# First mean pass of the GNN kernel: the segment scan reads the turned rows from PSUM, with two alternating turn banks

A Trainium2 kernel in raw Bass, reviewed for correctness before it was run.

## The reference

~~~python
import numpy as np
import jax
import jax.numpy as jnp
def _softmax(x, axis=-1):
    return jax.nn.softmax(x, axis=axis)
def _gelu(x):
    return jax.nn.gelu(x, approximate=True)
def _silu(x):
    return jax.nn.silu(x)
def _sigmoid(x):
    return jax.nn.sigmoid(x)
def _layernorm(x, axis=-1, eps=1e-05):
    m = jnp.mean(x, axis=axis, keepdims=True)
    v = jnp.var(x, axis=axis, keepdims=True)
    return (x - m) / jnp.sqrt(v + eps)
def _scatter_add(tgt, idx, src, axis=0):
    return tgt.at[idx].add(src)
def _segment_sum(src, seg, n):
    return jax.ops.segment_sum(src, seg, n)
kernel_name = 'mk_gnn_resnorm_d2_gnn_r32_5162a4'
def setup_inputs(seed: int=0):
    np.random.seed(seed)
    _w = jnp.asarray
    def _rec_inputs():
        import jax
        import jax.numpy as jnp
        _gk = jax.random.key(seed)
        x = -0.000202 + 1 * jax.random.normal(jax.random.fold_in(_gk, 1), (50000, 128), jnp.float32)
        src = jax.random.randint(jax.random.fold_in(_gk, 2), (25000,), 0, 50000, jnp.int32)
        dst = jnp.minimum((50000 * jax.random.uniform(jax.random.fold_in(_gk, 3), (25000,)) ** 2.0).astype(jnp.int32), 49999)
        _o = jnp.argsort(dst, stable=True)
        src = src[_o]
        dst = dst[_o]
        edge_attr_128 = -8.16379e-05 + 0.999858 * jax.random.normal(jax.random.fold_in(_gk, 11), (25000, 128), jnp.float32)
        return (x, src, dst, edge_attr_128)
    x, src, dst, edge_attr_128 = _rec_inputs()
    def _L0_gnn_setup():
        import jax, jax.numpy as jnp
        import numpy as np
        N_NODES = 50000
        N_EDGES = 25000
        D_IN = 128
        D_HID = 128
        D_OUT = 128
        def _sage_conv(x, src, dst, Wl, bl, Wr):
            msg = x[src]
            summed = jax.ops.segment_sum(msg, dst, num_segments=N_NODES)
            cnt = jax.ops.segment_sum(jnp.ones((src.shape[0],), x.dtype), dst, num_segments=N_NODES)
            mean = summed / jnp.maximum(cnt, 1.0)[:, None]
            return mean @ Wl.T + bl + x @ Wr.T
        key = jax.random.key(seed)
        ks = jax.random.split(key, 12)
        x = jax.random.normal(ks[0], (N_NODES, D_IN), dtype=jnp.float32)
        edge_index = jax.random.randint(ks[1], (2, N_EDGES), 0, N_NODES, dtype=jnp.int64)
        def lin(k, fan_in, fan_out):
            s = 1.0 / np.sqrt(fan_in)
            return jax.random.uniform(k, (fan_out, fan_in), jnp.float32, -s, s)
        dims = [(D_IN, D_HID), (D_HID, D_HID), (D_HID, D_OUT)]
        params = {}
        ki = 2
        for i, (fi, fo) in enumerate(dims):
            params[f'Wl{i}'] = lin(ks[ki], fi, fo)
            ki += 1
            params[f'bl{i}'] = jnp.zeros((fo,), jnp.float32)
            params[f'Wr{i}'] = lin(ks[ki], fi, fo)
            ki += 1
        return {'x': x, 'edge_index': edge_index, **params}
    _L0_gnn_all = _L0_gnn_setup()
    _L0_gnn_in = {k: v for k, v in _L0_gnn_all.items() if k in ('Wl0', 'bl0', 'Wr0', 'Wl1', 'bl1', 'Wr1', 'Wl2', 'bl2', 'Wr2')}
    del _L0_gnn_all
    def _L1_gnn_setup():
        import jax, jax.numpy as jnp
        import numpy as np
        N, E, DIM = (50000, 25000, 128)
        H, EH, HD = (8, 8, 16)
        key = jax.random.key(seed)
        ks = jax.random.split(key, 10)
        s = 0.05
        return {'x': jax.random.normal(ks[0], (N, DIM), jnp.float32), 'edges': jax.random.normal(ks[1], (E, DIM), jnp.float32), 'Wq': jax.random.normal(ks[2], (DIM, DIM), jnp.float32) * s, 'Wk': jax.random.normal(ks[3], (DIM, DIM), jnp.float32) * s, 'Wv': jax.random.normal(ks[4], (DIM, EH * HD), jnp.float32) * s, 'Wek': jax.random.normal(ks[5], (DIM, DIM), jnp.float32) * s, 'Wev': jax.random.normal(ks[6], (DIM, EH * HD), jnp.float32) * s, 'W_exp': jax.random.normal(ks[7], (H, EH), jnp.float32) * s, 'W_out': jax.random.normal(ks[8], (EH * HD, DIM), jnp.float32) * s, 'edge_index': jax.random.randint(ks[9], (2, E), 0, N, jnp.int64)}
    _L1_gnn_all = _L1_gnn_setup()
    _L1_gnn_in = {k: v for k, v in _L1_gnn_all.items() if k in ('Wq', 'Wk', 'Wv', 'Wek', 'Wev', 'W_exp', 'W_out')}
    del _L1_gnn_all
    return {'x': x, 'src': src, 'dst': dst, 'edge_attr_128': edge_attr_128, 'L0_gnn_Wl0': _L0_gnn_in['Wl0'], 'L0_gnn_bl0': _L0_gnn_in['bl0'], 'L0_gnn_Wr0': _L0_gnn_in['Wr0'], 'L0_gnn_Wl1': _L0_gnn_in['Wl1'], 'L0_gnn_bl1': _L0_gnn_in['bl1'], 'L0_gnn_Wr1': _L0_gnn_in['Wr1'], 'L0_gnn_Wl2': _L0_gnn_in['Wl2'], 'L0_gnn_bl2': _L0_gnn_in['bl2'], 'L0_gnn_Wr2': _L0_gnn_in['Wr2'], 'L1_gnn_Wq': _L1_gnn_in['Wq'], 'L1_gnn_Wk': _L1_gnn_in['Wk'], 'L1_gnn_Wv': _L1_gnn_in['Wv'], 'L1_gnn_Wek': _L1_gnn_in['Wek'], 'L1_gnn_Wev': _L1_gnn_in['Wev'], 'L1_gnn_W_exp': _L1_gnn_in['W_exp'], 'L1_gnn_W_out': _L1_gnn_in['W_out']}
def reference(x, src, dst, edge_attr_128, L0_gnn_Wl0, L0_gnn_bl0, L0_gnn_Wr0, L0_gnn_Wl1, L0_gnn_bl1, L0_gnn_Wr1, L0_gnn_Wl2, L0_gnn_bl2, L0_gnn_Wr2, L1_gnn_Wq, L1_gnn_Wk, L1_gnn_Wv, L1_gnn_Wek, L1_gnn_Wev, L1_gnn_W_exp, L1_gnn_W_out):
    import jax
    import jax.numpy as jnp
    def _L0_gnn_ref(x, edge_index, Wl0, bl0, Wr0, Wl1, bl1, Wr1, Wl2, bl2, Wr2):
        import jax, jax.numpy as jnp
        import numpy as np
        N_NODES = 50000
        N_EDGES = 25000
        D_IN = 128
        D_HID = 128
        D_OUT = 128
        def _sage_conv(x, src, dst, Wl, bl, Wr):
            msg = x[src]
            summed = jax.ops.segment_sum(msg, dst, num_segments=N_NODES)
            cnt = jax.ops.segment_sum(jnp.ones((src.shape[0],), x.dtype), dst, num_segments=N_NODES)
            mean = summed / jnp.maximum(cnt, 1.0)[:, None]
            return mean @ Wl.T + bl + x @ Wr.T
        src, dst = (edge_index[0], edge_index[1])
        h = _sage_conv(x, src, dst, Wl0, bl0, Wr0)
        h = jax.nn.relu(h)
        h = _sage_conv(h, src, dst, Wl1, bl1, Wr1)
        h = jax.nn.relu(h)
        h = _sage_conv(h, src, dst, Wl2, bl2, Wr2)
        return h
    def _L1_gnn_ref(x, edges, Wq, Wk, Wv, Wek, Wev, W_exp, W_out, edge_index):
        import jax, jax.numpy as jnp
        import numpy as np
        N, E, DIM = (50000, 25000, 128)
        H, EH, HD = (8, 8, 16)
        n = x.shape[0]
        scale = HD ** (-0.5)
        src, dst = (edge_index[0], edge_index[1])
        q = (x @ Wq).reshape(n, H, HD)[src]
        k = (x @ Wk).reshape(n, H, HD)[dst]
        v_nodes = (x @ Wv).reshape(n, EH, HD)
        v = v_nodes[dst]
        ek = (edges @ Wek).reshape(-1, H, HD)
        ev = (edges @ Wev).reshape(-1, EH, HD)
        attn = jnp.einsum('ehd,ehd->eh', q, (k + ek) * scale)
        attn = attn @ W_exp
        mx = jax.ops.segment_max(attn, src, num_segments=n)
        ex = jnp.exp(attn - mx[src])
        denom = jax.ops.segment_sum(ex, src, num_segments=n)
        attn = ex / denom[src]
        out_e = attn[:, :, None] * (v + ev)
        agg = jax.ops.segment_sum(out_e, src, num_segments=n)
        out = (v_nodes - agg).reshape(n, EH * HD) @ W_out
        return out
    edge_index = jnp.stack([src, dst])
    x = _layernorm(x + _L0_gnn_ref(x, edge_index, L0_gnn_Wl0, L0_gnn_bl0, L0_gnn_Wr0, L0_gnn_Wl1, L0_gnn_bl1, L0_gnn_Wr1, L0_gnn_Wl2, L0_gnn_bl2, L0_gnn_Wr2), axis=-1)
    x = _layernorm(x + _L1_gnn_ref(x, edge_attr_128, L1_gnn_Wq, L1_gnn_Wk, L1_gnn_Wv, L1_gnn_Wek, L1_gnn_Wev, L1_gnn_W_exp, L1_gnn_W_out, edge_index), axis=-1)
    return x
_drawn_inputs = setup_inputs
def setup_inputs(seed=0):
    import zlib
    import numpy as np
    out = dict(_drawn_inputs(seed))
    spreads = {'L0_gnn_bl0': (0.0, 0.428), 'L0_gnn_bl1': (0.0, 0.1), 'L0_gnn_bl2': (0.0, 0.1)}
    factors = {'L1_gnn_Wq': 8.0, 'L1_gnn_Wk': 8.0, 'L1_gnn_Wek': 8.0, 'L1_gnn_W_exp': 8.0}
    for name, (base, spread) in spreads.items():
        noise = np.random.default_rng([zlib.crc32(name.encode()), seed]).standard_normal(out[name].shape)
        drawn = base * np.exp(spread * noise) if base else spread * noise
        out[name] = jnp.asarray(drawn.astype(out[name].dtype))
    for name, factor in factors.items():
        out[name] = (out[name] * factor).astype(out[name].dtype)
    return out
~~~

## The kernel before

This version passed the check below.

Parts that the change does not touch are left out, as marked.

~~~python
from contextlib import ExitStack
import concourse.bass as bass
from concourse import mybir
F32 = mybir.dt.float32
I32 = mybir.dt.int32
BF16 = mybir.dt.bfloat16
ALU = mybir.AluOpType
ACT = mybir.ActivationFunctionType
P = 128
TPC = 4
CH = P * TPC
U = 8
BLOCK = 4
MARKS = 8
MARK_TILES = 200
LAG = 6
LINE = 256
SORT = P * LINE
LOGN = SORT.bit_length() - 1
EPS = 1e-5
RESET = -1e38
FAR = float(1 << 20)
class At:
    def __init__(self, phase, j, u, last=False, per=U):
        self.phase, self.j, self.u, self.last, self.per = phase, j, u, last, per
    def index(self):
        return self.j * self.per + self.u
    def slot(self, n):
# ... lines 29 to 39 left out
class Signal:
    def __init__(self, semaphore, name, buffers, by, phases, credit=None):
        self.n = buffers if by % 16 == 0 else 1
        self.sems = [semaphore(f"{name}{i}") for i in range(self.n)]
# ... lines 44 to 85 left out
def take(ap, start, n):
    return ap[start:start + n] if isinstance(start, int) else ap[bass.ds(start, n)]
def take_cols(ap, start, n):
    return ap[:, start:start + n] if isinstance(start, int) else ap[:, bass.ds(start, n)]
def by_tile(ap):
    return ap.rearrange("p (t d) -> p t d", t=TPC)
def gnn_kernel(nc, x, src, dst, ea, Wl0, bl0, Wr0, Wl1, bl1, Wr1, Wl2, bl2, Wr2,
               Wq, Wk, Wv, Wek, Wev, Wexp, Wout, out):
    N, D = x.shape
    E = src.shape[0]
    H = Wexp.shape[0]
    HD = D // H
    NC = -(-E // CH)
    NN = -(-N // CH)
    EP = NC * CH
    HALF = N // 2
    MARK_ROWS = E // MARK_TILES
    WIDE = 256
    COLS = -(-(N + 1) // WIDE)
# ... lines 105 to 107 left out
    def dram(name, shape, dt=F32):
        return nc.dram_tensor(name, shape, dt, kind="Internal").ap()
# ... lines 110 to 116 left out
    with ExitStack() as ctx:
        def sb(name, shape, dt=F32):
            return ctx.enter_context(nc.sbuf_tensor(name, shape, dt))
        def sem(name):
            return ctx.enter_context(nc.semaphore(name))
        bank = [ctx.enter_context(nc.psum_tensor(f"bank{i}", [P, CH], F32)) for i in range(8)]
# ... lines 123 to 135 left out
        ones3 = sb("ones3", [3, P], BF16)
        hsrc = sb("hsrc", [P, EP])
        carved = [0]
        def part(shape, dt=F32):
            n = 1
            for k in shape:
                n *= k
            ap = hsrc[:, carved[0]:carved[0] + n]
            carved[0] += n
            names = " ".join("abcd"[:len(shape)])
# ... lines 146 to 152 left out
        V = [part([2, LINE]) for _ in range(2)]
# ... lines 154 to 175 left out
        XN = sb("XN", [P, U, TPC, D])
# ... lines 177 to 195 left out
        GX = sb("GX", [P, U, TPC, D])
# ... lines 197 to 199 left out
        idx_d = sb("idx_d", [P, U, TPC], I32)
        flag = sb("flag", [P, 4, CH], BF16)
        h0, h1, h2 = (sb(f"h{i}", [P, 2, CH]) for i in range(3))
        seg = sb("seg", [P, 2, CH])
        prod = sb("prod", [P, 4, TPC, D])
        res = sb("res", [P, 3, TPC, D])
# ... lines 206 to 223 left out
        PL = part([U, 3, TPC, D])
        carved[0] = 0
        GP = part([U, TPC, D])
        GD = part([U, TPC, D])
# ... lines 228 to 241 left out
        W_FILES = [Wl0, Wr0, Wl1, Wr1, Wl2, Wr2, Wv, Wout, Wq, Wk, Wek, Wev]
        T_L, T_R, T_V, T_OUT, T_NOUT = (0, 2, 4), (1, 3, 5), 6, 7, 8
        V_SRC_A, V_DST_A, V_PUT_A, V_ID_B, V_SRC_B, V_PUT_B, V_HIGH_B, V_INV, V_HIGH_A = range(9)
        VALUE_BANK = (5, 0, 1, 2, 3, 4, 0, 1, 5)
        VALUE_AFTER = (0, 0, 0, 0, 0, 0, 2, 3, 1)
        CONST = 10
# ... lines 248 to 282 left out
        LOOK = [("mean0", NC), ("dst", NC)]
# ... lines 284 to 286 left out
        MEANS = [(f"mean{i}", NC) for i in range(3)]
        CHAIN = [("dense", NN), ("dst", NC)]
        NODES = [("dense", NN), ("attend", NN)]
        NORM = [("dense", NN), ("dst", NC), ("attend", 3 * NC)]
        DST, ATT, REST = [("dst", NC)], [("attend", NC)], [("rest", NC)]
        ATT2, ATT3 = [("attend", 2 * NC)], [("attend", 3 * NC)]
        POOLED = [*MEANS, ("dst", NC)]
        idx_ready = signal("idx_ready", U, 1, POOLED + ATT)
        put_ready = signal("put_ready", U, 1, DST + REST)
        gathered = signal("gathered", U, 64, MEANS + DST + ATT, 0)
        m_turned = signal("m_turned", 2, 1, MEANS)
        m_h = signal("m_h", 2, 1, MEANS)
        m_seg = signal("m_seg", 2, 1, MEANS)
        m_prod = signal("m_prod", 2, 1, MEANS)
        m_scaled = signal("m_scaled", 2, 1, MEANS)
# ... lines 302 to 312 left out
        n_log, n_rstd = signal("n_log", 2, 1, NORM), signal("n_rstd", 2, 1, NORM)
        n_done = signal("n_done", 2, 1, [("dense", NN), ("dst", NC), ("attend", NC)])
        x_out = signal("x_out", 4, 16, [("dense", NN), ("attend", 3 * NC)])
        put_done = signal("put_done", 4, 64, DST + REST, 0)
        put_free = signal("put_free", 4, 1, DST + REST)
        ea_got = signal("ea_got", U, 64, ATT, 0)
        dst_got = signal("dst_got", U, 64, ATT, 0)
        n_shift, n_node = signal("n_shift", 1, 1, ATT2), signal("n_node", 1, 1, ATT2)
        a_turned, a_kept = signal("a_turned", 1, 1, ATT3), signal("a_kept", 1, 1, ATT3)
        f_turned, f_kept = signal("f_turned", 1, 1, ATT2), signal("f_kept", 1, 1, ATT2)
        a_qk_psum, a_v_psum = signal("a_qk_psum", 1, 1, ATT), signal("a_v_psum", 1, 1, ATT)
        a_k, a_v = signal("a_k", 1, 1, ATT), signal("a_v", 1, 1, ATT)
        a_qk = signal("a_qk", 1, 1, ATT)
        a_logit = signal("a_logit", 1, 1, ATT)
        a_carry = signal("a_carry", 1, 1, ATT)
        a_max = signal("a_max", 2, 1, ATT)
        a_step1 = signal("a_step1", 1, 1, ATT)
        a_dmax = signal("a_dmax", 1, 1, ATT)
        a_exp = signal("a_exp", 1, 1, ATT)
        a_den = signal("a_den", 2, 1, ATT)
        a_wv = signal("a_wv", 1, 1, ATT)
        a_num = signal("a_num", 2, 1, ATT)
        a_rlog, a_rden = signal("a_rlog", 1, 1, ATT), signal("a_rden", 1, 1, ATT)
        a_agg = signal("a_agg", 2, 1, ATT)
        def norm_slot(c):
            return c.slot(3 if c.phase == "attend" else 2)
        def norm_rows(c):
            return by_tile(bank[6 if c.u % 3 else 7][:, :]) if c.phase == "attend" else res[:, norm_slot(c), :, :]
        def normed_by(c):
            if c.phase != "attend":
                return n_done, c, 2
            if c.u % 3 == 0:
                return n_done, c.chunk(3), 1
            return n_node, c.chunk(3).item(2, c.u % 3 - 1), 2
        def wait_normed(eng, c):
            sig, what, _ = normed_by(c)
            eng.wait_ge(sig.of(what), sig.after(what))
        def wait_norm_slot(eng, c):
            sig, what, ago = normed_by(c)
            eng.wait_ge(sig.of(what), sig.after(what, ago))
        def hold(eng, name):
            eng.sem_inc(held[name], 1)
        def file_rows(table, rows, c):
            return take(table, rows - CH if c.last else c.index() * CH, CH).rearrange("(q t) d -> q t d", t=TPC)
        def sorted_rows(table, c):
            return take(table, c.index() * CH, CH).rearrange("(t q) d -> q t d", q=P)
        def on_all(row, c):
            return take(row, c.index() * CH, CH).rearrange("(a n) -> a n", a=1).to_broadcast([P, CH])
        def first(f):
            return lambda c: f(At("dense", c.j, c.u))
        def second(f):
            return lambda c: f(c.later("dense", NC))
        plan = []
        for k in range(1, LOGN + 1):
            if k > 8:
                plan.append(("turn", 0))
            for b in range(k - 1, -1, -1):
                if k > 8 and b == 7:
                    plan.append(("turn", 0))
                plan.append(("compare", 1 << (b - 8 if b > 7 else b)))
            if k < LOGN:
                plan.append(("flip", k))
        block = ctx.enter_context(nc.Block())
        @block.sync
        def _(sp):
            for s in signals:
                for one in s.sems:
                    if s.credit:
                        sp.sem_inc(one, s.credit * s.by)
            sp.sem_inc(go, 1)
            sp.wait_ge(pad_ready, 2)
            whole = E // LINE
            most = whole // 16 * 16
            for w, row in enumerate((dst, src)):
                sp.dma_start(kin[0:most, w, :], row[0:most * LINE].rearrange("(p f) -> p f", f=LINE)).then_inc(keys_loaded, 16)
                sp.dma_start(kin[most:whole, w, :], row[most * LINE:whole * LINE].rearrange("(p f) -> p f", f=LINE)).then_inc(keys_loaded, 16)
                sp.dma_start(kin[whole:whole + 1, w, 0:E - whole * LINE], row[whole * LINE:E].rearrange("(a f) -> a f", a=1)).then_inc(keys_loaded, 16)
            sp.dma_start(mark_dst[0:MARK_ROWS, :], dst.rearrange("(p f) -> p f", f=MARK_TILES)).then_inc(mark_loaded, 16)
            for i, w in enumerate(W_FILES):
                sp.dma_start(wraw[:, i, :], w).then_inc(w_loaded, 16)
            for h in range(H):
# ... lines 394 to 431 left out
            def flag_load(c):
                sig = m_seg if c.phase != "attend" else a_step1
                sp.wait_ge(sig.of(c), sig.after(c, 4))
                hold(sp, "sp")
                sp.dma_start(flag[:, c.slot(4), :], on_all(reset_row if c.phase == "attend" else same_row, c)).then_inc(flag_in.of(c), 16)
            def prod_store(c):
                sp.wait_ge(m_scaled.of(c), m_scaled.after(c))
                hold(sp, "sp")
                sp.dma_start(sorted_rows(prod_table[int(c.phase[-1])], c), prod[:, c.slot(4), :, :]).then_inc(m_stored.of(c), 16)
            run(sp, "mean0", [(LAG + 3, flag_load), (2, low_load), (LAG, prod_store)], NC)
            look_done.end(sp, "mean0")
            run(sp, "mean1", [(6, flag_load), (8, first(x_load)), (1, prod_store), (0, first(x_store))], NC)
            run(sp, "mean2", [(6, flag_load), (8, second(x_load)), (1, prod_store), (0, second(x_store))], NC)
# ... lines 445 to 482 left out
        def _(pool):
# ... lines 484 to 501 left out
            def stage(c, signal_, *copies):
                first, count = c.slot(U), BLOCK if not isinstance(c.j, int) else min(BLOCK, NC - c.index())
                for to, cols in copies:
                    last = pool.tensor_copy(to[:, first:first + BLOCK, :].rearrange("p c t -> p (c t)"),
                                            take_cols(cols, c.index() * TPC, BLOCK * TPC))
                last.then_inc(signal_.of(c), count)
            def block_of(f):
# ... lines 509 to 514 left out
            def mean_stage(c):
                end = c.ahead(BLOCK - 1)
                pool.wait_ge(m_turned.of(end), m_turned.after(end, U))
                if c.phase == "mean1":
                    more = BLOCK - 1 if not isinstance(c.j, int) else min(BLOCK, NC - c.index()) - 1
                    pool.wait_ge(look_done.of(c), look_done.after(At("mean0", c.j, c.u + more)))
                stage(c, idx_ready, (idx_a, col_i[:, V_SRC_A, :] if c.phase == "mean0" else lookup[:, :]))
            def mean_gather(c):
                pool.wait_ge(idx_ready.of(c), idx_ready.after(c))
                pool.wait_ge(m_turned.of(c), m_turned.after(c, U))
                hold(pool, "pool")
                gather(GX, x if c.phase == "mean0" else prod_table[int(c.phase[-1]) - 1], idx_a, c, gathered)
            for i in range(3):
                if i:
# ... lines 529 to 543 left out
            def put(c):
                pool.wait_ge(put_ready.of(c), put_ready.after(c))
                if c.phase == "dst":
                    if isinstance(c.j, int) and c.index() == 0:
                        x_out.end(pool, "dense")
                    pool.wait_ge(n_done.of(c), n_done.after(c))
                    table, rows = xp, normed[:, c.slot(4), :, :]
                else:
                    pool.wait_ge(x_in.of(c), x_in.after(c))
                    table, rows = out, XN[:, c.slot(U), :, :]
                hold(pool, "pool")
                for t in range(TPC):
                    pool.indirect_dma_start(table,
                                            bass.IndirectOffsetOnAxis(ap=idx_b[:, c.slot(U), t:t + 1], axis=0),
                                            rows[:, t, :], None,
                                            bounds_check=N - 1, oob_is_err=False).then_inc(put_done.of(c), 16)
            def settle(c):
                pool.wait_ge(put_done.of(c), put_done.after(c))
                hold(pool, "pool")
                pool.sem_inc(put_free.of(c), 1)
            m_turned.end(pool, "mean2")
            run(pool, "dst", [(8, block_of(dst_stage)), (7, dst_gather), (2, block_of(put_stage)), (1, put),
                              (0, settle)], NC)
# ... lines 567 to 587 left out
        def _(pe):
# ... lines 589 to 635 left out
            mark(MARK_TILES)
            pe.wait_ge(cols_ready, 1)
            def rows_turned(rows, c):
                pe.wait_ge(t_kept.of(c), t_kept.after(c, 1))
                for t in range(TPC):
                    last = turn_in(bank[0][:, t * P:(t + 1) * P], rows[:, c.slot(U), t, 0:D])
                last.then_inc(t_done.of(c), 1)
            def chain_t(c):
                if c.phase == "dst":
                    pe.wait_ge(gathered.of(c), gathered.after(c))
                    rows_turned(GX, c)
                else:
                    pe.wait_ge(x_in.of(c), x_in.after(c))
                    rows_turned(XN, c)
            def layer(i, c, psum, before, kept_before, done, kept):
                pe.wait_ge(kept_before.of(c), kept_before.after(c))
                pe.wait_ge(kept.of(c), kept.after(c, 1))
                dst_phase = c.phase == "dst"
                last = pe.matmul(psum[:, :], wt[:, T_R[i], :], before[:, c.slot(2), :], start=True, stop=not dst_phase)
                if dst_phase:
                    pe.wait_ge(pl_in.of(c), pl_in.after(c))
                    for t in range(TPC):
                        last = pe.matmul(psum[:, t * P:(t + 1) * P], PL[:, c.slot(U), i, t, :], ident[:, :],
                                         start=False, stop=t == TPC - 1)
                last.then_inc(done.of(c), 1)
            def chain_1(c):
                layer(0, c, bank[1], h0, t_kept, u1_done, u1_kept)
            def chain_2(c):
                layer(1, c, bank[2], h1, u1_kept, u2_done, u2_kept)
            def chain_y(c):
                pe.wait_ge(u2_kept.of(c), u2_kept.after(c))
                pe.wait_ge(added.of(c), added.free(c))
                y = bank[6 + c.slot(2)]
                pe.matmul(y[:, :], ones3[:, :], b2row[:, :, :].rearrange("k t d -> k (t d)"), start=True, stop=False)
                for t in range(TPC):
                    last = pe.matmul(y[:, t * P:(t + 1) * P], h2[:, c.slot(2), t * P:(t + 1) * P], wt[:, T_R[2], :],
                                     start=False, stop=t == TPC - 1)
                last.then_inc(y_done.of(c), 1)
            def mean_turn(c):
                pe.wait_ge(gathered.of(c), gathered.after(c))
                pe.wait_ge(m_h.of(c), m_h.after(c, 1))
                psum = bank[5]
                if c.phase == "mean0":
                    for t in range(TPC):
                        last = turn_in(psum[:, t * P:(t + 1) * P], GX[:, c.slot(U), t, 0:D])
                else:
                    i = int(c.phase[-1]) - 1
                    pe.matmul(psum[:, :], wt[:, T_R[i], :], take_cols(hsrc, c.index() * CH, CH), start=True, stop=False)
                    for t in range(TPC):
                        last = pe.matmul(psum[:, t * P:(t + 1) * P], GX[:, c.slot(U), t, 0:D], ident[:, :],
                                         start=False, stop=t == TPC - 1)
                last.then_inc(m_turned.of(c), 1)
            def mean_prod(c):
                pe.wait_ge(m_seg.of(c), m_seg.after(c))
                pe.wait_ge(m_scaled.of(c), m_scaled.free(c))
                for t in range(TPC):
                    last = pe.matmul(bank[3 + c.slot(2)][:, t * P:(t + 1) * P], seg[:, c.slot(2), t * P:(t + 1) * P],
                                     wt[:, T_L[int(c.phase[-1])], :], start=True, stop=True)
                last.then_inc(m_prod.of(c), 1)
            def table_sums():
                pe.wait_ge(marks_in, 1)
                pe.matmul(bank[2][:, 0:COLS + 1], last_row[:, :], marks_sum[:, 1, :], start=True, stop=True).then_inc(marks_turned, 1)
                pe.wait_ge(marks_in, 2)
                pe.matmul(bank[0][:, 0:COLS], above[:, :], marks_g[:, 0, :], start=True, stop=True)
                pe.matmul(bank[1][:, 0:COLS], above[:, :], marks_g[:, 1, :], start=True, stop=False)
                pe.matmul(bank[1][:, 0:COLS], corner[:, :], marks_g[:, 0, :], start=False, stop=True).then_inc(marks_turned, 1)
                pe.wait_ge(table_ready, 1)
            def look_banks(c):
                return ((0, 1), (2, 6))[c.slot(2)] if c.phase == "mean0" else (3, 4)
            def look_up(c):
                pe.wait_ge(look_hot.of(c), look_hot.after(c))
                pe.wait_ge(look_done.of(c), look_done.after(c, 2 if c.phase == "mean0" else 1))
                if c.phase == "mean0":
                    pairs = [(hot[:, c.slot(2), a, :], node_table[:, a, b, :]) for a in range(2) for b in range(2)]
                else:
                    pairs = [(hot[:, c.slot(2), 0, :], dst_table[:, b, :]) for b in range(2)]
                width = COLS if c.phase == "mean0" else WIDE
                for t in range(TPC):
                    to = bank[look_banks(c)[t // 2]][:, t % 2 * width:(t % 2 + 1) * width]
                    for k, (rows, table) in enumerate(pairs):
                        last = pe.matmul(to, rows[:, t * P:(t + 1) * P], table, start=k == 0, stop=k == len(pairs) - 1)
                last.then_inc(look_sum.of(c), 1)
            for i in range(3):
                if i == 0:
                    run(pe, "mean0", [(LAG + 1, mean_turn), (0, look_up), (LAG, mean_prod)], NC, middle=table_sums)
                    look_done.end(pe, "mean0")
                else:
                    dense = first if i == 1 else second
                    run(pe, f"mean{i}", [(1, mean_prod), (3, mean_turn), (4, dense(chain_t)), (3, dense(chain_1)),
                                         (2, dense(chain_2)), (1, dense(chain_y))], NC)
                m_h.end(pe, f"mean{i}")
            m_scaled.end(pe, "mean2")
            run(pe, "dst", [(9, look_up), (4, chain_t), (3, chain_1), (2, chain_2), (1, chain_y)], NC)
            added.end(pe, "dst")
            look_done.end(pe, "dst")
            def att_turn(i):
                rows, sig = ((GX, ea_got), (GP, gathered), (GD, dst_got))[i]
                def f(c):
                    item = c.item(3, i)
                    pe.wait_ge(sig.of(c), sig.after(c))
                    pe.wait_ge(a_kept.of(item), a_kept.free(item))
                    for t in range(TPC):
                        last = turn_in(bank[0][:, t * P:(t + 1) * P], rows[:, c.slot(U), t, 0:D])
                    last.then_inc(a_turned.of(item), 1)
                return f
# ... lines 741 to 784 left out
            run(pe, "attend", [(0, att_y), (2, att_turn(1)), (1, node_turn(0)), (2, att_turn(2)), (1, node_turn(1)),
                                (0, node_y(0)), (2, att_qkv), (0, node_y(1)), (3, att_turn(0)), (2, att_logit)], NC)
        @block.scalar
        def _(act):
            act.preload_act_table_set("natural_log_exp_and_others")
            act.wait_ge(go, 1)
            act.wait_ge(pool_const, CONST)
            act.wait_ge(mark_ready, 1)
            for f in range(MARK_TILES):
                if f >= MARKS:
                    act.wait_ge(mark_used, f - MARKS + 1)
                act.activation(mark_a[0:MARK_ROWS, f % MARKS, :], count[0:MARK_ROWS, :], ACT.Sign, bias=mark_bias[0:MARK_ROWS, 0, f:f + 1])
                act.activation(mark_b[0:MARK_ROWS, f % MARKS, 0:COLS], count[0:MARK_ROWS, 0:COLS], ACT.Sign,
                               bias=mark_bias[0:MARK_ROWS, 1, f:f + 1]).then_inc(mark_made, 1)
            act.wait_ge(cols_ready, 1)
            act.wait_ge(rows_out, 64)
            def keep_t(c):
                act.wait_ge(t_done.of(c), t_done.after(c))
                act.wait_ge(u1_done.of(c), u1_done.free(c))
                act.activation(h0[:, c.slot(2), :], bank[0][:, :], ACT.Copy).then_inc(t_kept.of(c), 1)
            def keep_1(c):
                act.wait_ge(u1_done.of(c), u1_done.after(c))
                act.wait_ge(u2_done.of(c), u2_done.free(c))
                act.activation(h1[:, c.slot(2), :], bank[1][:, :], ACT.Relu, bias=bcol[:, 0:1]).then_inc(u1_kept.of(c), 1)
            def keep_2(c):
                act.wait_ge(u2_done.of(c), u2_done.after(c))
                act.wait_ge(y_done.of(c), y_done.free(c))
                act.activation(h2[:, c.slot(2), :], bank[2][:, :], ACT.Relu, bias=bcol[:, 1:2]).then_inc(u2_kept.of(c), 1)
            def inverse_root(c):
                s = norm_slot(c)
                act.wait_ge(n_aggr.of(c), n_aggr.after(c))
                act.activation(logv[:, s, :], mv[:, s, :, 1], ACT.Ln, bias=eps[:, 0:1]).then_inc(n_log.of(c), 1)
                act.wait_ge(n_log.of(c), n_log.after(c))
                wait_norm_slot(act, c)
                act.activation(rstd[:, s, :], logv[:, s, :], ACT.Exp, scale=-0.5).then_inc(n_rstd.of(c), 1)
            def mean_keep(c):
                act.wait_ge(m_turned.of(c), m_turned.after(c))
                i = int(c.phase[-1])
                h = take_cols(hsrc, c.index() * CH, CH)
                if i == 0:
                    act.activation(h, bank[5][:, :], ACT.Copy).then_inc(m_h.of(c), 1)
                else:
                    act.activation(h, bank[5][:, :], ACT.Relu, bias=bcol[:, i - 1:i]).then_inc(m_h.of(c), 1)
            for i in range(3):
                if i:
                    m_seg.end(act, f"mean{i - 1}")
                if i == 0:
                    run(act, "mean0", [(0, mean_keep)], NC)
                else:
                    dense = first if i == 1 else second
                    run(act, f"mean{i}", [(3, mean_keep), (4, dense(keep_t)), (3, dense(keep_1)),
                                          (2, dense(keep_2)), (1, dense(inverse_root))], NC)
            run(act, "dst", [(4, keep_t), (3, keep_1), (2, keep_2), (1, inverse_root)], NC)
            y_done.end(act, "dst")
            def att_keep(i):
                def f(c):
                    item, y = c.item(3, i), c.item(3, 0)
                    act.wait_ge(a_turned.of(item), a_turned.after(item))
                    if i == 1:
                        act.wait_ge(y_done.of(y), y_done.after(y, 12))
                        to = src_t[:, c.slot(4), :]
                    else:
                        act.wait_ge(a_v_psum.of(c), a_v_psum.after(c, 2))
                        to = (h2 if i else h0)[:, c.slot(2), :]
                    act.activation(to, bank[0][:, :], ACT.Copy).then_inc(a_kept.of(item), 1)
                return f
            def node_keep(half):
                def f(c):
                    item, node = c.item(3, 1 + half), c.item(2, half)
                    act.wait_ge(f_turned.of(node), f_turned.after(node))
                    act.wait_ge(y_done.of(item), y_done.after(item, 6))
                    act.activation(node_t[:, node.slot(4), :], bank[1][:, :], ACT.Copy).then_inc(f_kept.of(node), 1)
                return f
            def att_k(c):
                act.wait_ge(a_qk_psum.of(c), a_qk_psum.after(c))
                act.wait_ge(a_qk.of(c), a_qk.free(c))
                act.activation(k_sb[:, :], bank[3][:, :], ACT.Copy).then_inc(a_k.of(c), 1)
            def att_v(c):
                act.wait_ge(a_v_psum.of(c), a_v_psum.after(c))
                act.wait_ge(a_wv.of(c), a_wv.after(c, 2))
                act.activation(v_sb[:, c.slot(2), :], bank[4][:, :], ACT.Copy).then_inc(a_v.of(c), 1)
            def att_exp(c):
                act.wait_ge(a_dmax.of(c), a_dmax.after(c))
# ... lines 868 to 893 left out
        def _(dve):
# ... lines 895 to 903 left out
            link(dve.memset(carry_row[:, :, :], 0.0))
            link(dve.memset(seg[:, :, :], 0.0))
            link(dve.memset(lookup[:, :], 0))
            w = [one[:, :] for one in work]
# ... lines 908 to 1055 left out
            dve.memset(work[5][:, 0:1], 0.0).then_inc(cols_ready, 1)
            def add(rows, c):
                s = norm_slot(c)
                y = by_tile(bank[6 + c.slot(2)][:, :])
                dve.wait_ge(y_done.of(c), y_done.after(c))
                wait_norm_slot(dve, c)
                if c.phase == "dst":
                    dve.tensor_tensor(res[:, s, :, :], y, rows, ALU.add).then_inc(added0.of(c), 1)
                    dve.wait_ge(added0.of(c), added0.after(c))
                    dve.wait_ge(pl_in.of(c), pl_in.after(c))
                    dve.tensor_tensor(res[:, s, :, :], res[:, s, :, :], PL[:, c.slot(U), 2, :, :], ALU.add).then_inc(added.of(c), 1)
                else:
                    dve.tensor_tensor(res[:, s, :, :], y, rows, ALU.add).then_inc(added.of(c), 1)
                dve.wait_ge(added.of(c), added.after(c))
                measure(c)
            def measure(c):
                s, rows = norm_slot(c), norm_rows(c)
                for t in range(TPC):
                    last = dve.bn_stats(stats[:, s, t, :], rows[:, t, :])
                last.then_inc(n_stats.of(c), 1)
                dve.wait_ge(n_stats.of(c), n_stats.after(c))
                hold(dve, "dve")
                for t in range(TPC):
                    last = dve.bn_aggr(mv[:, s, t, :], stats[:, s, t, :])
                last.then_inc(n_aggr.of(c), 1)
            def norm(c):
                s, (sig, what, _) = norm_slot(c), normed_by(c)
                dve.wait_ge(n_rstd.of(c), n_rstd.after(c))
                if c.phase == "dst":
                    dve.wait_ge(put_free.of(c), put_free.free(c))
                else:
                    dve.wait_ge(x_out.of(c), x_out.free(c))
                for t in range(TPC):
                    last = dve.tensor_scalar(normed[:, c.slot(4), t, :], norm_rows(c)[:, t, :], mv[:, s, t, 0:1],
                                             rstd[:, s, t:t + 1], ALU.subtract, ALU.mult)
                last.then_inc(sig.of(what), 1)
            def add_x(c):
                add(XN[:, c.slot(U), :, :], c)
            def add_gathered(c):
                add(GX[:, c.slot(U), :, 0:D], c)
            def mean_seg(c):
                dve.wait_ge(m_h.of(c), m_h.after(c))
                dve.wait_ge(flag_in.of(c), flag_in.after(c))
                dve.wait_ge(m_prod.of(c), m_prod.free(c))
                before = c.ahead(-1)
                dve.wait_ge(m_seg.of(before), m_seg.after(before))
                dve.tensor_tensor_scan(seg[:, c.slot(2), :], flag[:, c.slot(4), :], take_cols(hsrc, c.index() * CH, CH),
                                       seg[:, before.slot(2), CH - 1:CH], ALU.mult, ALU.add).then_inc(m_seg.of(c), 1)
            def mean_scale(c):
                dve.wait_ge(m_prod.of(c), m_prod.after(c))
                dve.wait_ge(m_stored.of(c), m_stored.free(c))
                inv = take_cols(col_f[:, 1, :], c.index() * TPC, TPC).rearrange("p (t a) -> p t a", a=1).to_broadcast([P, TPC, D])
                dve.tensor_tensor(prod[:, c.slot(4), :, :], by_tile(bank[3 + c.slot(2)][:, :]), inv, ALU.mult)\
                   .then_inc(m_scaled.of(c), 1)
            def make_table():
                dve.wait_ge(mark_used, MARK_TILES)
                for a in range(2):
                    link(dve.tensor_copy(marks_sum[:, a, 1:COLS + 1], bank[6 + a][:, 0:COLS]))
                    link(dve.tensor_scalar(marks_sum[:, a, 0:1], bank[6 + a][:, COLS - 1:COLS], -1.0, None, ALU.mult))
                dve.memset(pick_f[:, 0, 0:1], 0.0).then_inc(marks_in, 1)
                dve.wait_ge(marks_turned, 1)
                link(dve.tensor_copy(marks_r[:, :], bank[2][:, 0:COLS + 1]))
                for a in range(2):
                    link(dve.tensor_tensor(marks_w[:, a, :], marks_sum[:, a, :], marks_r[:, :], ALU.add))
                    link(dve.tensor_tensor(marks_g[:, a, :], marks_w[:, a, 1:COLS + 1], marks_w[:, a, 0:COLS], ALU.subtract))
                    link(dve.tensor_scalar(marks_g[:, a, :], marks_g[:, a, :], 0.25, None, ALU.mult))
                dve.memset(pick_f[:, 0, 1:2], 0.0).then_inc(marks_in, 1)
                link(dve.tensor_scalar(marks_r[:, :], marks_r[:, :], 0.5, float(E) / 2 - 1 - EP, ALU.mult, ALU.add))
                dve.wait_ge(marks_turned, 2)
                for a in range(2):
                    link(dve.tensor_scalar(marks_c[:, a, :], bank[a][:, 0:COLS], 1.0, None, ALU.min))
                    link(dve.tensor_tensor(marks_g[:, a, :], marks_g[:, a, :], marks_r[:, 0:COLS], ALU.add))
                    link(dve.tensor_tensor(marks_g[:, a, :], marks_g[:, a, :], marks_c[:, a, :], ALU.mult))
                    link(dve.tensor_scalar(marks_t[:, a, :], marks_g[:, a, :], float(EP), None, ALU.add))
                    part_i = marks_c[:, a, :].bitcast(I32)
                    link(dve.tensor_scalar(part_i, marks_t[:, a, :], 8, 8, ALU.logical_shift_right, ALU.logical_shift_left))
                    link(dve.tensor_copy(node_table[:, a, 0, :], part_i))
                    link(dve.tensor_scalar(part_i, marks_t[:, a, :], WIDE - 1, None, ALU.bitwise_and))
                    link(dve.tensor_copy(node_table[:, a, 1, :], part_i))
                dve.memset(pick_f[:, 0, 0:1], 0.0).then_inc(table_ready, 1)
            def look_hot_rows(c):
                s = c.slot(2)
                dve.wait_ge(low_in.of(c), low_in.after(c))
                dve.wait_ge(look_sum.of(c), look_sum.after(c, 2))
                for a in range(2 if c.phase == "mean0" else 1):
                    last = dve.tensor_scalar(hot[:, s, a, :], low_all[:, s, :], low_bias[:, a:a + 1], None, ALU.is_equal)
                last.then_inc(look_hot.of(c), 1)
            def look_take(c):
                s = c.slot(2)
                banks, width, high = ((((0, 1), (2, 6))[s], COLS, high_src[:, :]) if c.phase == "mean0"
                                      else ((3, 4), WIDE, col_f[:, 0, :]))
                dve.wait_ge(look_sum.of(c), look_sum.after(c))
                for t in range(TPC):
                    last = dve.scalar_tensor_tensor(picked[:, t, 0:width], count[:, 0:width],
                                                    take_cols(high, c.index() * TPC + t, 1),
                                                    bank[banks[t // 2]][:, t % 2 * width:(t % 2 + 1) * width],
                                                    ALU.is_equal, ALU.mult, accum_out=pick_f[:, s, t:t + 1])
                last.then_inc(look_pick.of(c), 1)
                dve.wait_ge(look_pick.of(c), look_pick.after(c))
                hold(dve, "dve")
                dve.tensor_copy(take_cols(lookup, c.index() * TPC, TPC), pick_f[:, s, :]).then_inc(look_done.of(c), 1)
            for i in range(3):
                if i == 0:
                    run(dve, "mean0", [(LAG + 1, mean_seg), (LAG, mean_scale), (1, look_hot_rows), (0, look_take)], NC,
                        middle=make_table)
                else:
# ... lines 1162 to 1172 left out
            def att_max(c):
                s, before = c.slot(2), c.ahead(-1)
                top, prev = runmax[:, s, 1:CH + 1], runmax[:, s, 0:CH]
                reset, logit = flag[:, c.slot(4), :], bank[5][:, :]
                dve.wait_ge(a_max.of(before), a_max.after(before))
                dve.tensor_copy(runmax[:, s, 0:1], runmax[:, before.slot(2), CH:CH + 1]).then_inc(a_carry.of(c), 1)
# ... lines 1179 to 1226 left out
_INS = ["x", "src", "dst", "edge_attr_128", "L0_gnn_Wl0", "L0_gnn_bl0", "L0_gnn_Wr0", "L0_gnn_Wl1", "L0_gnn_bl1",
        "L0_gnn_Wr1", "L0_gnn_Wl2", "L0_gnn_bl2", "L0_gnn_Wr2", "L1_gnn_Wq", "L1_gnn_Wk", "L1_gnn_Wv", "L1_gnn_Wek",
        "L1_gnn_Wev", "L1_gnn_W_exp", "L1_gnn_W_out"]
def kernel(**inputs):
# ... lines 1231 to 1236 left out
    for name in _INS:
        a = _np.ascontiguousarray(inputs[name])
        arrays[f"in_{name}_dram"] = a
        args.append(nc.dram_tensor(f"in_{name}_dram", a.shape, _mybir.dt.from_np(a.dtype), kind="ExternalInput").ap())
    x = arrays["in_x_dram"]
    args.append(nc.dram_tensor("out_0_dram", x.shape, _mybir.dt.from_np(x.dtype), kind="ExternalOutput").ap())
# ... lines 1243 to 1246 left out
~~~

## The change

In the first mean pass, the Vector engine's segment scan no longer waits for the Scalar engine to copy the turned rows into `hsrc`. It scans them directly from the PSUM bank that the Tensor engine has just filled, while the Scalar engine makes its copy for the later passes. Turned chunks alternate between banks 5 and 7, so the next turn can start while the previous chunk is still being read. The Tensor engine waits for both readers of a bank before it fills that bank again.

~~~diff
--- before.py
+++ after.py
@@ -349,8 +349,10 @@
             eng.wait_ge(sig.of(what), sig.after(what))
         def wait_norm_slot(eng, c):
             sig, what, ago = normed_by(c)
             eng.wait_ge(sig.of(what), sig.after(what, ago))
+        def turn_bank(c):
+            return (5, 7)[c.slot(2)]
         def hold(eng, name):
             eng.sem_inc(held[name], 1)
         def file_rows(table, rows, c):
             return take(table, rows - CH if c.last else c.index() * CH, CH).rearrange("(q t) d -> q t d", t=TPC)
@@ -672,10 +674,15 @@
                                      start=False, stop=t == TPC - 1)
                 last.then_inc(y_done.of(c), 1)
             def mean_turn(c):
                 pe.wait_ge(gathered.of(c), gathered.after(c))
-                pe.wait_ge(m_h.of(c), m_h.after(c, 1))
-                psum = bank[5]
+                if c.phase == "mean0":
+                    pe.wait_ge(m_h.of(c), m_h.after(c, 2))
+                    pe.wait_ge(m_seg.of(c), m_seg.after(c, 2))
+                    psum = bank[turn_bank(c)]
+                else:
+                    pe.wait_ge(m_h.of(c), m_h.after(c, 1))
+                    psum = bank[5]
                 if c.phase == "mean0":
                     for t in range(TPC):
                         last = turn_in(psum[:, t * P:(t + 1) * P], GX[:, c.slot(U), t, 0:D])
                 else:
@@ -821,9 +828,9 @@
                 act.wait_ge(m_turned.of(c), m_turned.after(c))
                 i = int(c.phase[-1])
                 h = take_cols(hsrc, c.index() * CH, CH)
                 if i == 0:
-                    act.activation(h, bank[5][:, :], ACT.Copy).then_inc(m_h.of(c), 1)
+                    act.activation(h, bank[turn_bank(c)][:, :], ACT.Copy).then_inc(m_h.of(c), 1)
                 else:
                     act.activation(h, bank[5][:, :], ACT.Relu, bias=bcol[:, i - 1:i]).then_inc(m_h.of(c), 1)
             for i in range(3):
                 if i:
@@ -1093,14 +1100,19 @@
                 add(XN[:, c.slot(U), :, :], c)
             def add_gathered(c):
                 add(GX[:, c.slot(U), :, 0:D], c)
             def mean_seg(c):
-                dve.wait_ge(m_h.of(c), m_h.after(c))
+                if c.phase == "mean0":
+                    dve.wait_ge(m_turned.of(c), m_turned.after(c))
+                    rows = bank[turn_bank(c)][:, :]
+                else:
+                    dve.wait_ge(m_h.of(c), m_h.after(c))
+                    rows = take_cols(hsrc, c.index() * CH, CH)
                 dve.wait_ge(flag_in.of(c), flag_in.after(c))
                 dve.wait_ge(m_prod.of(c), m_prod.free(c))
                 before = c.ahead(-1)
                 dve.wait_ge(m_seg.of(before), m_seg.after(before))
-                dve.tensor_tensor_scan(seg[:, c.slot(2), :], flag[:, c.slot(4), :], take_cols(hsrc, c.index() * CH, CH),
+                dve.tensor_tensor_scan(seg[:, c.slot(2), :], flag[:, c.slot(4), :], rows,
                                        seg[:, before.slot(2), CH - 1:CH], ALU.mult, ALU.add).then_inc(m_seg.of(c), 1)
             def mean_scale(c):
                 dve.wait_ge(m_prod.of(c), m_prod.after(c))
                 dve.wait_ge(m_stored.of(c), m_stored.free(c))
~~~

## The check

The check is the build for the chip, then a run in the instruction-level simulator with its race detector on. The run must end, and the outputs must be finite and agree with the reference within bounds. The ways it can end:

A. it passes
B. a data race: two accesses to the same memory (SBUF, PSUM or DRAM) that nothing orders, a PSUM bank conflict among them
C. a semaphore race: a wait that different increments can meet, or an increment or clear that is not ordered with a wait and can change what the wait sees
D. deadlock or hang: instructions wait on each other for ever, whether the build finds the cycle, the simulator stops, or the run times out
E. NaN or inf turns up in an output or on the way
F. wrong values: finite, but they differ from the reference by more than the check allows
G. a read of memory that was never written or still holds another tile's data, or an access out of bounds
H. the build refuses the kernel: no space, an operand or instruction that the hardware rules do not allow, or a check of the builder such as low-precision accumulation
I. the chip stops the program with an error

## The review, before the run

**Two readers of one turn bank.** In `mean0`, PE fills `bank[turn_bank(c)]` and raises `m_turned`. ACT's `mean_keep` waits for `m_turned` and reads all 512 columns. DVE's `mean_seg` now also waits only for `dve.wait_ge(m_turned.of(c), m_turned.after(c))` and scans the same 512 columns.

The old `m_h` wait put DVE behind ACT, and nothing does so now. The other waits in `mean_seg` (`flag_in`, `m_prod`, the previous `m_seg`) say nothing about ACT's copy of chunk c. From chunk 0 on, ACT and DVE can therefore be in one bank on the same partitions together.

The Trainium skill's PSUM page counts this as a bank collision even though both accesses are reads. It gives a wrong read and an error on hardware. The rest of the visible code gives each bank one reader at a time, so the old kernel does not show that such a pair is tolerated.

**Bank 7 before the table is made.** `make_table` reads `bank[6 + a][:, 0:COLS]` for a = 0, 1 after `mark_used` reaches 200. Banks 6 and 7 therefore still hold the mark sums until then.

`table_sums` and `make_table` are passed as `middle=`, and the body of `run` is not shown. The likely meaning is "after the leading steps, before step 0", since otherwise each could simply be called before `run`. `mean_turn` leads by LAG + 1 = 7, so chunks 0 to 6 would be turned first. Chunks 1, 3 and 5 go to bank 7 and overwrite the a = 1 sums.

DVE passes `mean_seg(5)`, which waits for `m_turned`, before `make_table`. PE's next write to bank 7 is chunk 7, behind `table_ready`. The bad read is therefore ordered: no write/read race, but `marks_sum[:, 1, :]` would hold node features. `marks_r` comes from it as well, so `node_table`, `lookup` and the `mean1` gather indices would be wrong. That means wrong values, or perhaps an index out of range.

**Reuse of the turn banks.** Chunk c reuses the bank of c-2. PE waits for `m_h.after(c, 2)` and `m_seg.after(c, 2)`, so both readers have finished. Safe.

**Into `mean1`.** Chunk 48 is the last (NC = 49) and sits in bank 5. PE waited for its `m_seg` in `mean_prod`, and `m_h.end(pe, ...)` covers ACT. The first `mean1` turn into bank 5 and the first `chain_y` into bank 7 are both ordered. Safe.

**`hsrc`.** ACT still writes every chunk. PE reads it in `mean1` after `m_h.end`. DVE takes the old `m_h` branch in the later passes. ACT's `m_seg.end` before the next pass still stands. Safe.

**Other banks in `mean0`.** Lookups use 0, 1, 2 and 6, products use 3 and 4, and turns use 5 and 7. These sets are disjoint once the table exists. Safe.

**Deadlock.** At step i PE turns chunk i+7 and needs `m_seg` of i+5, which DVE issued two steps earlier. DVE then needs `m_turned` of i+7 and `m_prod` of i+5, which PE issued in this step and the last one. No cycle.

**Counts.** No increment was added or removed. The waits that PE and DVE gained are on counters that already rise once per chunk. The look-back of 2 matches the form of waits already used elsewhere.

**Operands and numerics.** The scan has one PSUM tensor input, and its `flag` and initial value are in SBUF. That meets the one-PSUM-input rule. ACT's Copy was fp32 to fp32, so scanning the bank directly gives the same numbers.

**Least trust.** The unordered ACT/DVE pair comes first in time, at chunk 0. If the detector ignores two reads of one bank, the bank 7 overwrite is next and should spoil the lookup.

A 0.08, B 0.47, C 0.02, D 0.02, E 0.03, F 0.31, G 0.05, H 0.01, I 0.01

Forecast: B

## The result

The version failed with a data race.

~~~text
PsumBankConflict: PSUM bank conflict (core 0): DVE READ(bank5) and the earlier Activation READ(bank5) both use PSUM bank 5, partitions 0-31, and nothing orders them: the earlier instruction is Activation instruction #401 and engine DVE is only synchronized with Activation instructions through #400. Two engines may not access one 2048-byte PSUM bank within the same 32-partition quadrant at the same time, reads included and whether or not their bytes overlap (here partitions 0-127 on Activation and 0-127 on DVE): the bank is one single-ported RAM per partition and the hardware does not arbitrate. On trn2 the NEFF runs to completion and NRT reports TRAINIUM_NC_ERROR_TYPE_PSUM_COLLISION (NRT_EXEC_COMPLETED_WITH_ERR, code 1004), a colliding read can return corrupted data and a colliding Activation or DVE write is mostly dropped; measured for every pairing of a PE write, an Activation read or write and a DVE read or write in one block, clean across quadrants and across banks. Order the two with a semaphore wait, or put them on different banks. (neuron-cc's scheduler fences such pairs, in a pass concourse does not run; Tile serializes the accesses to each PSUM bank.)
Prior Instruction I-10969 : ACT Activation out=[dt.float32@hsrc_set:R[Activation_tmp_10967][[25088, 128], [1, 512]]] in=[dt.float32@bank5_set:[[512, 128], [1, 512]], 0, 1, 0] func=ActivationFunctionType.Copy  update:S[m_h0]++1
Current Instruction I-13994 : DVE TensorScalarPtr wait:S[m_seg0]>=24 out=[dt.float32@seg_set:[[1024, 128], [1, 512]]] in=[dt.bfloat16@flag_set:[[2048, 128], [1, 512]], dt.float32@seg_set+1023:[[1024, 128], [1, 1]], dt.float32@bank5_set:[[512, 128], [1, 512]]] op0=AluOpType.mult reverse0=False op1=AluOpType.add reverse1=False apply_transpose=False is_tensor_scalar_addr=False is_scalar_tensor_tensor=True is_tensor_tensor_scan=True negate_second_output=False  update:S[m_seg0]++1
~~~

## The repair

A later version passed the same check. Against the failing version:

~~~diff
--- before.py
+++ after.py
@@ -345,19 +345,19 @@
                 return n_done, c.chunk(3), 1
             return n_node, c.chunk(3).item(2, c.u % 3 - 1), 2
         def wait_normed(eng, c):
             sig, what, _ = normed_by(c)
             eng.wait_ge(sig.of(what), sig.after(what))
         def wait_norm_slot(eng, c):
             sig, what, ago = normed_by(c)
             eng.wait_ge(sig.of(what), sig.after(what, ago))
         def turn_bank(c):
-            return (5, 7)[c.slot(2)]
+            return (5, 2)[c.slot(2)]
         def hold(eng, name):
             eng.sem_inc(held[name], 1)
         def file_rows(table, rows, c):
             return take(table, rows - CH if c.last else c.index() * CH, CH).rearrange("(q t) d -> q t d", t=TPC)
         def sorted_rows(table, c):
             return take(table, c.index() * CH, CH).rearrange("(t q) d -> q t d", q=P)
         def on_all(row, c):
             return take(row, c.index() * CH, CH).rearrange("(a n) -> a n", a=1).to_broadcast([P, CH])
         def first(f):
@@ -695,26 +695,26 @@
             def mean_prod(c):
                 pe.wait_ge(m_seg.of(c), m_seg.after(c))
                 pe.wait_ge(m_scaled.of(c), m_scaled.free(c))
                 for t in range(TPC):
                     last = pe.matmul(bank[3 + c.slot(2)][:, t * P:(t + 1) * P], seg[:, c.slot(2), t * P:(t + 1) * P],
                                      wt[:, T_L[int(c.phase[-1])], :], start=True, stop=True)
                 last.then_inc(m_prod.of(c), 1)
             def table_sums():
                 pe.wait_ge(marks_in, 1)
-                pe.matmul(bank[2][:, 0:COLS + 1], last_row[:, :], marks_sum[:, 1, :], start=True, stop=True).then_inc(marks_turned, 1)
+                pe.matmul(bank[0][:, WIDE:WIDE + COLS + 1], last_row[:, :], marks_sum[:, 1, :], start=True, stop=True).then_inc(marks_turned, 1)
                 pe.wait_ge(marks_in, 2)
                 pe.matmul(bank[0][:, 0:COLS], above[:, :], marks_g[:, 0, :], start=True, stop=True)
                 pe.matmul(bank[1][:, 0:COLS], above[:, :], marks_g[:, 1, :], start=True, stop=False)
                 pe.matmul(bank[1][:, 0:COLS], corner[:, :], marks_g[:, 0, :], start=False, stop=True).then_inc(marks_turned, 1)
                 pe.wait_ge(table_ready, 1)
             def look_banks(c):
-                return ((0, 1), (2, 6))[c.slot(2)] if c.phase == "mean0" else (3, 4)
+                return ((0, 1), (6, 7))[c.slot(2)] if c.phase == "mean0" else (3, 4)
             def look_up(c):
                 pe.wait_ge(look_hot.of(c), look_hot.after(c))
                 pe.wait_ge(look_done.of(c), look_done.after(c, 2 if c.phase == "mean0" else 1))
                 if c.phase == "mean0":
                     pairs = [(hot[:, c.slot(2), a, :], node_table[:, a, b, :]) for a in range(2) for b in range(2)]
                 else:
                     pairs = [(hot[:, c.slot(2), 0, :], dst_table[:, b, :]) for b in range(2)]
                 width = COLS if c.phase == "mean0" else WIDE
                 for t in range(TPC):
@@ -819,20 +819,23 @@
                 act.activation(h2[:, c.slot(2), :], bank[2][:, :], ACT.Relu, bias=bcol[:, 1:2]).then_inc(u2_kept.of(c), 1)
             def inverse_root(c):
                 s = norm_slot(c)
                 act.wait_ge(n_aggr.of(c), n_aggr.after(c))
                 act.activation(logv[:, s, :], mv[:, s, :, 1], ACT.Ln, bias=eps[:, 0:1]).then_inc(n_log.of(c), 1)
                 act.wait_ge(n_log.of(c), n_log.after(c))
                 wait_norm_slot(act, c)
                 act.activation(rstd[:, s, :], logv[:, s, :], ACT.Exp, scale=-0.5).then_inc(n_rstd.of(c), 1)
             def mean_keep(c):
-                act.wait_ge(m_turned.of(c), m_turned.after(c))
                 i = int(c.phase[-1])
+                if i == 0:
+                    act.wait_ge(m_seg.of(c), m_seg.after(c))
+                else:
+                    act.wait_ge(m_turned.of(c), m_turned.after(c))
                 h = take_cols(hsrc, c.index() * CH, CH)
                 if i == 0:
                     act.activation(h, bank[turn_bank(c)][:, :], ACT.Copy).then_inc(m_h.of(c), 1)
                 else:
                     act.activation(h, bank[5][:, :], ACT.Relu, bias=bcol[:, i - 1:i]).then_inc(m_h.of(c), 1)
             for i in range(3):
                 if i:
                     m_seg.end(act, f"mean{i - 1}")
                 if i == 0:
@@ -1120,19 +1123,19 @@
                 dve.tensor_tensor(prod[:, c.slot(4), :, :], by_tile(bank[3 + c.slot(2)][:, :]), inv, ALU.mult)\
                    .then_inc(m_scaled.of(c), 1)
             def make_table():
                 dve.wait_ge(mark_used, MARK_TILES)
                 for a in range(2):
                     link(dve.tensor_copy(marks_sum[:, a, 1:COLS + 1], bank[6 + a][:, 0:COLS]))
                     link(dve.tensor_scalar(marks_sum[:, a, 0:1], bank[6 + a][:, COLS - 1:COLS], -1.0, None, ALU.mult))
                 dve.memset(pick_f[:, 0, 0:1], 0.0).then_inc(marks_in, 1)
                 dve.wait_ge(marks_turned, 1)
-                link(dve.tensor_copy(marks_r[:, :], bank[2][:, 0:COLS + 1]))
+                link(dve.tensor_copy(marks_r[:, :], bank[0][:, WIDE:WIDE + COLS + 1]))
                 for a in range(2):
                     link(dve.tensor_tensor(marks_w[:, a, :], marks_sum[:, a, :], marks_r[:, :], ALU.add))
                     link(dve.tensor_tensor(marks_g[:, a, :], marks_w[:, a, 1:COLS + 1], marks_w[:, a, 0:COLS], ALU.subtract))
                     link(dve.tensor_scalar(marks_g[:, a, :], marks_g[:, a, :], 0.25, None, ALU.mult))
                 dve.memset(pick_f[:, 0, 1:2], 0.0).then_inc(marks_in, 1)
                 link(dve.tensor_scalar(marks_r[:, :], marks_r[:, :], 0.5, float(E) / 2 - 1 - EP, ALU.mult, ALU.add))
                 dve.wait_ge(marks_turned, 2)
                 for a in range(2):
                     link(dve.tensor_scalar(marks_c[:, a, :], bank[a][:, 0:COLS], 1.0, None, ALU.min))
@@ -1148,19 +1151,19 @@
             def look_hot_rows(c):
                 s = c.slot(2)
                 dve.wait_ge(low_in.of(c), low_in.after(c))
                 dve.wait_ge(look_sum.of(c), look_sum.after(c, 2))
                 for a in range(2 if c.phase == "mean0" else 1):
                     last = dve.tensor_scalar(hot[:, s, a, :], low_all[:, s, :], low_bias[:, a:a + 1], None, ALU.is_equal)
                 last.then_inc(look_hot.of(c), 1)
             def look_take(c):
                 s = c.slot(2)
-                banks, width, high = ((((0, 1), (2, 6))[s], COLS, high_src[:, :]) if c.phase == "mean0"
+                banks, width, high = ((((0, 1), (6, 7))[s], COLS, high_src[:, :]) if c.phase == "mean0"
                                       else ((3, 4), WIDE, col_f[:, 0, :]))
                 dve.wait_ge(look_sum.of(c), look_sum.after(c))
                 for t in range(TPC):
                     last = dve.scalar_tensor_tensor(picked[:, t, 0:width], count[:, 0:width],
                                                     take_cols(high, c.index() * TPC + t, 1),
                                                     bank[banks[t // 2]][:, t % 2 * width:(t % 2 + 1) * width],
                                                     ALU.is_equal, ALU.mult, accum_out=pick_f[:, s, t:t + 1])
                 last.then_inc(look_pick.of(c), 1)
                 dve.wait_ge(look_pick.of(c), look_pick.after(c))
~~~

## Which parts matter

Each of these was run through the same check:

- the repair without its part at lines 704 to 704 (from `pe.matmul(bank[2][:, 0:COLS + 1], last_row[:, :], marks_sum[:, 1, :], `) of the failing version: failed with a data race ("PsumBankConflict: PSUM bank conflict (core 0): PE WRITE(bank2) and the earlier Activation READ(bank2) both use PSUM bank 2, partitions 0-31, and nothing orders them: the earlier instruction is Activation instruction #406 and engine PE is only synchronized with Activation instructions through #405. Two engines may not access one 2048-byte PSUM bank within the same 32-partition quadrant at the same time, reads included and whether or not their bytes overlap (here partitions 0-127 on Activation and 0-127 on PE): the bank is one single-ported RAM per partiti")
- the repair without its part at lines 711 to 711 (from `return ((0, 1), (2, 6))[c.slot(2)] if c.phase == "mean0" else (3, 4)`) of the failing version: read memory that it had not written, or went out of bounds ("RuntimeError: Attempt to read data for psum tensor bank7 (id: 8) accessed memory that's uninitialized")
- the repair without its part at lines 1157 to 1157 (from `banks, width, high = ((((0, 1), (2, 6))[s], COLS, high_src[:, :]) if c`) of the failing version: failed with a data race ("PsumBankConflict: PSUM bank conflict (core 0): DVE READ(bank2) and the earlier PE WRITE(bank2) both use PSUM bank 2, partitions 0-31, and nothing orders them: the earlier instruction is PE instruction #593 and engine DVE is only synchronized with PE instructions through #589. Two engines may not access one 2048-byte PSUM bank within the same 32-partition quadrant at the same time, reads included and whether or not their bytes overlap (here partitions 0-127 on PE and 0-127 on DVE): the bank is one single-ported RAM per partition and the hardware does not ")
- only the part of the repair at lines 354 to 354 (from `return (5, 7)[c.slot(2)]`) of the failing version: failed with a data race, as before
- only the part of the repair at lines 704 to 704 (from `pe.matmul(bank[2][:, 0:COLS + 1], last_row[:, :], marks_sum[:, 1, :], `) of the failing version: failed with a data race, as before
- only the part of the repair at lines 711 to 711 (from `return ((0, 1), (2, 6))[c.slot(2)] if c.phase == "mean0" else (3, 4)`) of the failing version: failed with a data race, as before

## Why

**The fault.** Before the change, `mean_seg` waited with `dve.wait_ge(m_h.of(c), m_h.after(c))` and read `hsrc`, so DVE came after ACT's copy. In `mean0` it now waits with `dve.wait_ge(m_turned.of(c), m_turned.after(c))` and scans `bank[turn_bank(c)]`. `mean_keep` waits for the same `m_turned` and reads the same 512 columns. PE's one increment releases both engines. The other waits in `mean_seg` (`flag_in`, `m_prod`, the previous `m_seg`) do not cover ACT's copy of that chunk.

**The message.** ACT's mark loop issues two activations in each of `MARK_TILES` = 200 trips, which makes 400. DVE is synchronised through #400, and the earlier reader is #401, a Copy from bank 5 into `hsrc`. If the numbering starts at 1 and leaves out the table preload, that is chunk 0. The scan agrees: it writes `seg` slot 0, reads `flag` slot 0, and takes its initial value at `seg_set+1023`, the last column of slot 1. Bank 5 belongs to slot 0.

**What cures it.** The repair makes `mean_keep` wait with `act.wait_ge(m_seg.of(c), m_seg.after(c))` in `mean0`. The scan itself raises `m_seg`, so ACT reads a bank only after DVE has finished with it. PE still waits for `m_h.after(c, 2)` before it refills the bank. This is a real order, not a silenced check. The part was not run alone or left out. However, three other parts run alone still failed with the race. The runs that left out one bank part and kept this wait stopped at other places.

**The bank moves.** With `(5, 7)`, the early turns enter bank 7 while `make_table` still needs the mark sums from `bank[6 + a]`. The run without the part at line 704 shows the timing. There ACT's #406 conflicts with PE's write to bank 2. Counting from #401 as chunk 0, #406 is chunk 5, an odd chunk, turned before `table_sums`. PE knew of #405, chunk 4, which it had waited for when turning chunk 6.

In the failing version, chunks 1, 3 and 5 would likewise overwrite bank 7 before `make_table` reads it. ACT's copy of chunk 5 would also be unordered with that DVE read. Adding only the new ACT wait should therefore meet another conflict, this time on bank 7 (not run).

The repair turns into `(5, 2)`, so bank 2 must lose its other users in `mean0`:

- `table_sums` and the copy into `marks_r` move to bank 0, columns 256 to 452 (`COLS` = 196, so 197 columns). Leaving out the PE half gave the bank 2 conflict above. The DVE half was not run apart.
- `look_banks` and the banks in `look_take` become `(6, 7)` for slot 1. Without line 711, a read of bank 7 met unwritten bytes (by the code, DVE's read in `look_take`). Without line 1157, DVE read bank 2 against a PE write. These are two halves of one edit.

None of the bank moves touches the reported bank 5 pair. They are needed because the second turn bank must be free of the table's sums while the table is being made, and of the lookups for the rest of `mean0`.

**Not settled.** The failing run stopped at the first conflict, so the bank 7 damage is traced from code and the run without line 704, not observed. The body of `run` is not printed.

## On a chip

Yes: the Trainium skill's PSUM page says that a ScalarE read and a VectorE read of one bank and quadrant at the same time raise a collision error and mostly return wrong data, and the tool message says that such a read can return corrupted data. Here both reads are released by one increment, so overlap is likely, though no timing is shown; wrong rows could enter `hsrc` or `seg`, and a run in which the reads collide would end with status 1004.

## The review in hindsight

The forecast was right, and the deciding step was to ask which wait still placed DVE behind ACT: "The old `m_h` wait put DVE behind ACT, and nothing does so now." The review then counted two reads as a collision and placed it at chunk 0, which agrees with #401.

The second suspicion, the bank 7 overwrite, was not reached by the failing run. The reading that seven chunks are turned before the table is made is supported by the run without line 704.

There is one real flaw in that part. The review says "The bad read is therefore ordered: no write/read race" and goes on to wrong values. It checked PE's write against DVE's read, but not ACT's copy of chunk 5 from bank 7. DVE's waits up to `make_table` cover ACT only through chunk 4, by way of PE's `m_h.after(c, 2)` at chunk 6. With the first pair repaired and the banks left at `(5, 7)`, the next failure should again be a bank conflict (not run). Applying the two-reader rule to `make_table` as well would have shown this.

## What to carry to other kernels

When a reader is moved from an SBUF copy to the PSUM bank behind it, list every other engine that reads or writes that bank: two reads by different engines within the same 32-partition quadrant of it need an order just as a read and a write do. A wait on the producer's signal does not order two consumers released by it. When a phase takes over another bank, check that bank's users in the warm-up trips too, and move the writer and the reader of any displaced result together.
